# A change to a kernel

A Trainium2 kernel in raw Bass. Each change is traced through the code before it is run; then its result is given, and at the end why.

## The inputs

The reference program's inputs, by name, type and shape:

~~~text
x: float32 [8, 128, 256]
ctx_2048: float32 [8, 128, 256]
mask_BxS2_bf1: bool [8, 128]
L0_xattn_Wq: float32 [256, 256]
L0_xattn_bq: float32 [256]
L0_xattn_Wkv: float32 [256, 512]
L0_xattn_bkv: float32 [512]
L0_xattn_Wp: float32 [256, 256]
L0_xattn_bp: float32 [256]
L0_ffn_gate_w: float32 [8, 256]
L0_ffn_gate_proj_w: float32 [8, 176, 256]
L0_ffn_up_proj_w: float32 [8, 176, 256]
L0_ffn_down_proj_w: float32 [8, 256, 176]
L0_ffn_shared_gate_proj_w: float32 [704, 256]
L0_ffn_shared_up_proj_w: float32 [704, 256]
L0_ffn_shared_down_proj_w: float32 [256, 704]
L0_ffn_shared_expert_gate_w: float32 [1, 256]
L1_ffn_gate_weight: float32 [32, 256]
L1_ffn_gate_up_proj: float32 [32, 192, 256]
L1_ffn_down_proj: float32 [32, 256, 96]
L1_ffn_similarity: float32 [32, 32]
L2_xattn_ln_w: float32 [256]
L2_xattn_ln_b: float32 [256]
L2_xattn_wq: float32 [2048, 256]
L2_xattn_wq_scale: float32 []
L2_xattn_q_in_scale: float32 [256]
L2_xattn_wqx: float32 [2048, 256]
L2_xattn_wqx_scale: float32 []
L2_xattn_qx_in_scale: float32 [256]
L2_xattn_wk: float32 [1024, 256]
L2_xattn_wk_scale: float32 []
L2_xattn_k_in_scale: float32 [256]
L2_xattn_wv: float32 [1024, 256]
L2_xattn_wv_scale: float32 []
L2_xattn_v_in_scale: float32 [256]
L2_xattn_w_kv_x: float32 [2048, 256]
L2_xattn_qln_w: float32 [128]
L2_xattn_qln_b: float32 [128]
L2_xattn_kln_w: float32 [128]
L2_xattn_kln_b: float32 [128]
L2_xattn_qxln_w: float32 [128]
L2_xattn_qxln_b: float32 [128]
L2_xattn_kxln_w: float32 [128]
L2_xattn_kxln_b: float32 [128]
L2_xattn_wproj: float32 [256, 4096]
L2_xattn_proj_w_scale: float32 []
L2_xattn_proj_in_scale: float32 []
L2_xattn_proj_smooth: float32 [4096]
L2_ffn_Wg: float32 [8, 256, 256]
L2_ffn_Wu: float32 [8, 256, 256]
L2_ffn_Wd: float32 [8, 256, 256]
L2_ffn_Wr: float32 [256, 8]
L2_ffn_temperature: float32 [1]
L3_xattn_Wq: float32 [256, 256]
L3_xattn_Wk: float32 [256, 64]
L3_xattn_Wv: float32 [256, 64]
L3_xattn_Wo: float32 [256, 256]
L3_ffn_router_weight: float32 [64, 256]
L3_ffn_gate_up_proj: float32 [64, 256, 192]
L3_ffn_down_proj: float32 [64, 96, 256]
~~~

## The kernel

This version passes the check below. Parts that the changes do not touch are left out, as marked.

~~~python
from contextlib import ExitStack
import numpy as np
import concourse.bass as bass
from concourse import mybir
F32 = mybir.dt.float32
BF16 = mybir.dt.bfloat16
I16 = mybir.dt.int16
I32 = mybir.dt.int32
U8 = mybir.dt.uint8
U32 = mybir.dt.uint32
ALU = mybir.AluOpType
ACT = mybir.ActivationFunctionType
AX = mybir.AxisListType.X
P = 128
D = 256
KD = D // P
B = 8
T = B * P
LN_EPS = 1e-5
HALF = 512
class Program:
    def __init__(self, nc, ctx, dram, out):
        self.nc, self.ctx, self.dram, self.out = nc, ctx, dram, out
        self.sems = []
    def sem(self, name):
        self.sems.append(self.nc.alloc_semaphore(name=name))
        return self.sems[-1]
    def credit(self, eng, sem, n):
        cell = self.credits[:, self.n_credits:self.n_credits + 1]
        self.n_credits += 1
        if eng is self.nc.scalar:
            eng.activation(cell, self.ident[:, 0:1], ACT.Copy).then_inc(sem, n)
        else:
            eng.memset(cell, 0.0).then_inc(sem, n)
    def sb(self, name, shape, dt=F32):
        return self.ctx.enter_context(self.nc.sbuf_tensor(name, shape, dt))
# ... lines 37 to 42 left out
    ch, rest_in = Chain(pool, pg.sem("l2_split_steps")), pg.sem("l2_rest_in")
    pool.wait_ge(pg.l2_w_in, 16 * 3)
    for half, sets in enumerate((((K_, 0, 1), (Q_, 1024, 2)), ((V_, 0, 1), (QX, 1024, 2)))):
# ... lines 46 to 48 left out
        for which, base, n in sets:
# ... lines 50 to 61 left out
    pg.sems = []
# ... lines 63 to 65 left out
    pg.x = pg.sb("x_res", [P, B, D])
    pg.xn = pg.sb("x_norm", [P, B, D])
    pg.xnT = pg.sb("x_normT", [P, KD, T])
    pg.ident = pg.sb("ident", [P, P])
    pg.identb = pg.sb("identb", [P, P], BF16)
    pg.credits, pg.n_credits = pg.sb("credits", [P, 64]), 0
    pg.ctxt = pg.sb("ctx_tok", [P, B, D])
    pg.ctxT = pg.sb("ctxT", [P, KD, T])
    x_in, id0, id1, c_in, c_tr, c_ev = (pg.sem(n) for n in ("x_in", "id_zero", "id_set", "ctx_in", "ctx_turned", "ctx_kept"))
    with ExitStack() as st:
        ps = [st.enter_context(nc.psum_tensor(f"su_ps{i}", [P, HALF], F32)) for i in range(4)]
# ... lines 77 to 106 left out
def norm(pg, name, src, to_zero=None, raw_in=None):
# ... lines 108 to 110 left out
        pg.l2_w3 = pg.sb("l2_w3", [P, 3, KD, 6144], BF16)
        pg.l2_wx = pg.sb("l2_wx", [P, KD, 2048])
        pg.l2_in_scale = pg.sb("l2_in_scale", [P, 4 * KD])
        pg.l2_raw = raw_in.enter_context(nc.sbuf_tensor("l2_raw", [P, KD, 3072], F32))
        pg.l2_w_in = pg.nc.alloc_semaphore(name="l2_w_in")
# ... lines 116 to 120 left out
        rs = st.enter_context(nc.sbuf_tensor(f"{name}_rs", [P, 3, B], F32))
        ps = [st.enter_context(nc.psum_tensor(f"{name}_ps{i}", [P, HALF], F32)) for i in range(4)]
# ... lines 123 to 174 left out
def experts(pg, name, n_chunks, slots, body, weights, scratch, tiles, segments, pool_prog=None):
    nc = pg.nc
    moving = isinstance(tiles, int)
    w_in = [pg.sem(f"{name}_w_in{j}") for j in range(slots)]
    route_in = [pg.sem(f"{name}_route_in{j}") for j in range(2)]
    gu_done, silu_done, mul_done, h_done, slot_free, added = (
        pg.sem(f"{name}_{n}") for n in ("gu_done", "silu_done", "mul_done", "h_done", "slot_free", "added"))
    def loop(eng, start, count, step):
        def one(base, i=None):
# ... lines 184 to 196 left out
        def sb(n, shape, dt=F32):
            return st.enter_context(nc.sbuf_tensor(f"{name}_{n}", shape, dt))
# ... lines 199 to 208 left out
            def rows(at, n):
                return scratch[bass.ds(at, n), :].unsqueeze(1).to_broadcast([n, P // n, T])
# ... lines 211 to 300 left out
        self.eng, self.sem, self.n, self.base = eng, sem, 0, 0
    def add(self, ins):
        self.n += 1
        ins.then_inc(self.sem, 1)
    def wait(self):
        self.eng.wait_ge(self.sem, self.base + self.n)
    def link(self, ins):
        self.add(ins)
        self.wait()
def router(pg, name, E, rows, w_key, scratch, allocate, pool_prog, act_prog, vector_prog, pe_prog=None, sp_prog=None, slots=None):
# ... lines 311 to 314 left out
    r.name, r.E, r.pg = name, E, pg
    r.w_in, r.logits, r.steps, r.route, r.turned, r.kept, r.stored, r.consts, r.act_done, r.vec_done, r.pe_done, r.const_steps, r.const_in = (
        pg.sem(f"{name}_{s}") for s in ("w_in", "logits", "steps", "route", "turned", "kept", "stored", "consts",
                                        "act_done", "vec_done", "pe_done", "const_steps", "const_in"))
    with ExitStack() as st:
        def sb(m, shape, dt=F32):
            return st.enter_context(nc.sbuf_tensor(f"{name}_{m}", shape, dt))
        def psum(m, shape, dt=F32):
            return st.enter_context(nc.psum_tensor(f"{name}_{m}", shape, dt))
        n_logits = pg.dram[w_key].shape[2]
        r.w = sb("w", [P, KD, n_logits])
        r.io = sb("iota", [P, E])
# ... lines 327 to 329 left out
        r.at = sb("at", [P, B, 8], U32)
# ... lines 331 to 407 left out
        r.one = sb("one", [P, 2, B, E])
# ... lines 409 to 420 left out
    nc, E, K, S = pg.nc, 32, 8, 4
    THRESHOLD = 0.5
    def allocate(r, sb, psum):
        r.one = sb("one", [P, B, K, E])
# ... lines 425 to 433 left out
        r.rows = [psum(f"rows{i}", [P, HALF]) for i in range(2)]
# ... lines 435 to 469 left out
        one = r.one[:].rearrange("p b k e -> p (b k) e")
# ... lines 471 to 486 left out
        top, keep, kept_w, moved_w, seen = flat
# ... lines 488 to 512 left out
        r.one = sb("one", [P, 2, B, E])
# ... lines 514 to 556 left out
def carried(eng, body):
    body(0, 0, False, True)
    with eng.Fori(0, (B - 2) // 2) as i:
        body(i * 2 + 1, 1, True, True)
        body(i * 2 + 2, 0, True, True)
    body(B - 1, 1, True, True)
    body(B, 0, True, False)
def is_last(b):
    return isinstance(b, int) and b == B - 1
def behind(step, k, b, u, old, new, count):
    if k >= 0 and new:
        step(b, u, k)
    if k < 0 and old:
        step(b - 1, 1 - u, k + count)
def attention_l1(pg):
    nc, H, C = pg.nc, 8, 16
# ... lines 573 to 575 left out
    const, masks, qm_in, cb_in, vz_in, scores, maxed, nm_turned, augmented, shifted, exped, pv, recip, scaled, added = (
        pg.sem(f"l1x_{m}") for m in sems)
    with ExitStack() as st:
        def sb(m, shape, dt=F32):
            return st.enter_context(nc.sbuf_tensor(f"l1x_{m}", shape, dt))
        def psum(m, shape, dt=F32):
            return st.enter_context(nc.psum_tensor(f"l1x_{m}", shape, dt))
# ... lines 583 to 589 left out
        nm = sb("nm", [P, 2, KD, P])
        qa = sb("qa", [P, 2, D])
        pT = sb("pT", [P, 2, 4, KD, D])
        rec = sb("rec", [P, D])
        on = sb("on", [P, 2, D])
        ring = [psum(f"r{i}", [P, 2, 2 * D]) for i in range(3)]
        nmT = psum("nmT", [P, 2 * D])
        po = psum("po", [P, 2, D])
        block = st.enter_context(nc.Block())
        split = (slice(0, 1), slice(1, B))
        uses = []
        slot_of = {}
# ... lines 602 to 607 left out
        def freed(eng, kind, q, pr):
            u = slot_of[kind, q, pr]
            if u >= 3:
                k, q0, p0 = uses[u - 3]
                eng.wait_ge(maxed if k == "s" else exped, 2 * q0 + p0 + 1)
            return ring[u % 3]
        @block.gpsimd
        def _(pool):
# ... lines 616 to 618 left out
            for par in range(2):
                for j in range(4):
                    rows = slice(32 * j, 32 * j + 32)
                    g.affine_select(out=quarter[rows, par:par + 1], in_=quarter[rows, par:par + 1],
                                    compare_op=(ALU.is_gt if par == 0 else ALU.is_ge), fill=0.0,
                                    base=(C if par == 0 else -C), pattern=[[0, 1]],
# ... lines 625 to 636 left out
            for b in range(B):
                pool.wait_ge(scaled, b + 1)
                g.tensor_tensor(pg.x[:, b, :], pg.x[:, b, :], on[:, b % 2, :], ALU.add).then_inc(added, 1)
        @block.tensor
        def _(pe):
            def score(q, pr):
                b, par = divmod(q, 2)
                ps = freed(pe, "s", q, pr)
# ... lines 645 to 647 left out
                for mh in range(2):
                    for jj in range(2):
                        rows = slice(32 * (2 * pr + jj), 32 * (2 * pr + jj) + 32)
                        last = nc.tensor.matmul(ps[:, jj, mh * D:(mh + 1) * D], qm[rows, par, b, mh * P:(mh + 1) * P], cb[rows, par, b, :],
                                                start=True, stop=True)
                last.then_inc(scores, 1)
            def turn_max(q):
                pe.wait_ge(maxed, 2 * q + 2)
                if q >= 1:
                    pe.wait_ge(augmented, q)
                for mh in range(2):
                    last = nc.tensor.transpose(nmT[:, mh * P:(mh + 1) * P], nm[:, q % 2, mh, :], pg.ident[:])
                last.then_inc(nm_turned, 1)
            def shift(q, pr):
                b, par = divmod(q, 2)
                ps = freed(pe, "t", q, pr)
                if pr == 0:
                    pe.wait_ge(augmented, q + 1)
                for nh in range(2):
                    for jj in range(2):
                        rows = slice(32 * (2 * pr + jj), 32 * (2 * pr + jj) + 32)
                        last = nc.tensor.matmul(ps[:, jj, nh * D:(nh + 1) * D], cb[rows, par, b, nh * P:(nh + 1) * P], qa[rows, par, :],
                                                start=True, stop=True)
                last.then_inc(shifted, 1)
            def value(q):
                b, par = divmod(q, 2)
                pe.wait_ge(exped, 2 * q + 2)
                if par == 0 and b >= 1:
                    pe.wait_ge(scaled, b)
                if q == 0:
                    pe.wait_ge(vz_in, 2 + 2 + 2 * KD)
                for nh in range(KD):
                    for what in range(2):
                        for j in range(4):
                            rows = slice(32 * j, 32 * j + 32)
# ... lines 683 to 685 left out
                last.then_inc(pv, 1)
# ... lines 687 to 699 left out
        def _(act):
            act.wait_ge(masks, 2)
            for half in split:
                for par in range(2):
                    nc.scalar.activation(cb[:, par, half, :], pg.ctxt[:, half, :], ACT.Identity, scale=own[:, par:par + 1],
                                         bias=other[:, par:par + 1]).then_inc(cb_in, 1)
            for q in range(Q):
                for pr in range(2):
                    act.wait_ge(shifted, 2 * q + pr + 1)
                    if q >= 2:
                        act.wait_ge(pv, q - 1)
                    ps = ring[slot_of["t", q, pr] % 3]
                    nc.scalar.activation(pT[:, q % 2, 2 * pr:2 * pr + 2].rearrange("p j k n -> p (j k n)"),
                                         ps[:].rearrange("p j n -> p (j n)"), ACT.Exp).then_inc(exped, 1)
        @block.vector
        def _(dve):
# ... lines 716 to 719 left out
            for half in split:
                for par in range(2):
                    v.tensor_scalar(qm[:, par, half, :], pg.xn[:, half, :], quarter[:, par:par + 1], None, ALU.mult).then_inc(qm_in, 1)
            def top(q, pr):
                par = q % 2
                z = C * (1 - par)
                ps = ring[slot_of["s", q, pr] % 3]
                out = nm[:, par].rearrange("p m (j r) -> p j m r", r=32)[:, 2 * pr:2 * pr + 2, :, z]
                dve.wait_ge(scores, 2 * q + pr + 1)
                v.tensor_reduce(out, ps[:].rearrange("p j (m n) -> p j m n", m=2), AX, ALU.max, negate=True).then_inc(maxed, 1)
            def augment(q):
                b, par = divmod(q, 2)
                dve.wait_ge(nm_turned, q + 1)
                if q >= 2:
                    dve.wait_ge(shifted, 2 * (q - 1))
                if q == 0:
                    dve.wait_ge(qm_in, 4)
                v.tensor_tensor(qa[:, par, :], nmT[:, 0:D], qm[:, par, b, :], ALU.add).then_inc(augmented, 1)
            def scale(b):
                dve.wait_ge(pv, 2 * b + 2)
                v.reciprocal(rec[:], po[:, 1, :]).then_inc(recip, 1)
                dve.wait_ge(recip, b + 1)
                if b >= 2:
                    dve.wait_ge(added, b - 1)
                v.tensor_tensor(on[:, b % 2, :], po[:, 0, :], rec[:], ALU.mult).then_inc(scaled, 1)
            for i in range(Q + 3):
                if i < Q:
                    top(i, 0)
                if i >= 4 and i % 2 == 0:
                    scale((i - 4) // 2)
                if 0 <= i - 1 < Q:
                    augment(i - 1)
                if i < Q:
# ... lines 753 to 953 stand in the diff
    ch.link(v.tensor_scalar(step, step, 2.0 ** -6, 256.0, ALU.max, ALU.min))
    ch.link(v.scalar_tensor_tensor(out=wide, in0=step, scalar=1.5 * 2.0 ** 20, in1=z, op0=ALU.mult, op1=ALU.add))
    return v.scalar_tensor_tensor(out=out, in0=step, scalar=-1.5 * 2.0 ** 20, in1=wide, op0=ALU.mult, op1=ALU.add)
LNW, LNB, IN_SCALE, AFFINE, SMOOTH = 0, KD, 2 * KD, 2 * KD + 4 * KD, 2 * KD + 4 * KD + 8
N_COLS = SMOOTH + 32
Q_, QX, K_, V_ = range(4)
def attention_l2(pg):
    nc, G, DH = pg.nc, 8, 128
    U = 4
    W = U * DH
    SCALE = 1.0 / np.sqrt(DH)
    norm(pg, "l2xm", pg.xn)
    outer = ExitStack()
    with outer:
        def ob(m, shape, dt=F32):
            return outer.enter_context(nc.sbuf_tensor(f"l2x_{m}", shape, dt))
        wp = ob("wp", [P, 32, D], BF16)
# ... lines 971 to 973 left out
        cols_in, lnt, inverse, divided, steps, rounded, wp_kept = (
            pg.sem(f"l2q_{m}") for m in ("cols_in", "ln_affine", "inverse", "divided", "steps", "rounded", "wp_kept"))
        wp_in = [pg.sem(f"l2q_wp_in{i}") for i in range(2)]
        with ExitStack() as st:
            def sb(m, shape, dt=F32):
                return st.enter_context(nc.sbuf_tensor(f"l2q_{m}", shape, dt))
# ... lines 980 to 986 left out
            jobs = [(k, j) for k in range(KD) for j in range(4)]
            @block.sync
            def _(sp):
                sp.dma_start(cols[:], pg.dram["l2_cols"]).then_inc(cols_in, 16)
                sp.dma_start(scales[:], pg.dram["l2_scales"].unsqueeze(0).to_broadcast([P, 6])).then_inc(cols_in, 16)
                for q in range(16):
                    if q >= 2:
                        sp.wait_ge(wp_kept, q - 1)
                    sp.dma_start(wps[:, q % 2], pg.dram["l2_wp"][:, 2 * q:2 * q + 2, :]).then_inc(wp_in[q % 2], 16)
            @block.scalar
            def _(act):
                act.wait_ge(cols_in, 32)
                for k in range(KD):
                    nc.scalar.activation(lnT[:, k, :], pg.xnT[:, k, :], ACT.Identity, scale=cols[:, LNW + k:LNW + k + 1],
                                         bias=cols[:, LNB + k:LNB + k + 1]).then_inc(lnt, 1)
                act.wait_ge(inverse, 1)
                act.wait_ge(lnt, KD)
                for n, (k, j) in enumerate(jobs):
# ... lines 1005 to 1007 left out
                    nc.scalar.activation(z[:, n % 2], lnT[:, k, :], ACT.Copy, scale=rin[:, c:c + 1]).then_inc(divided, 1)
            @block.gpsimd
            def _(pool):
                def keep(q):
                    pool.wait_ge(wp_in[q % 2], 16 * (q // 2) + 16)
                    nc.gpsimd.tensor_copy(wp[:, 2 * q:2 * q + 2, :], wps[:, q % 2]).then_inc(wp_kept, 1)
# ... lines 1014 to 1017 left out
            def _(dve):
                ch = Chain(dve, steps)
                dve.wait_ge(cols_in, 32)
                nc.vector.reciprocal(rin[:], cols[:, IN_SCALE:IN_SCALE + 4 * KD]).then_inc(inverse, 1)
# ... lines 1022 to 1031 left out
        with ExitStack() as st:
            def sb(m, shape, dt=F32):
                return st.enter_context(nc.sbuf_tensor(f"l2x_{m}", shape, dt))
            def psum(m, shape, dt=F32):
                return st.enter_context(nc.psum_tensor(f"l2x_{m}", shape, dt))
# ... lines 1037 to 1040 left out
            half = sb("half", [P, 5, U])
            mv = sb("mv", [P, 4, U, 2])
            bn = sb("bn", [P, 4, U, 6])
            rs = sb("rs", [P, 4, 3, U])
            kT = sb("kT", [P, 2, G, P])
            qT = sb("qT", [P, 2, 4, U, P])
            v = pg.xnT
            mx = sb("mx", [P, 2, U])
            sm = sb("sm", [P, 2, U])
            rsm = sb("rsm", [P, 2, U])
            p, pT = (pg.xn[:, 4 * i:4 * i + 4, :].rearrange("p (i a) (c n) -> p i (a c) n", a=2, c=2) for i in range(2))
# ... lines 1052 to 1056 left out
            pr = [psum(f"pr{i}", [P, U, DH]) for i in range(2)]
            tr = psum("tr", [P, U, P])
            s_ps = [psum(f"s{i}", [P, U, P]) for i in range(2)]
            pt = psum("pt", [P, U, P])
            o_ps = psum("o", [P, U, P])
# ... lines 1062 to 1114 left out
            def _(pe):
                def fn(pi, ai, zi):
                    for t in range(8):
                        if pi is not None and t < 8:
# ... lines 1119 to 1121 left out
                            if side == 0 or 2 <= t < 6:
                                src = xq[:, (K_, K_, Q_, Q_, Q_, Q_, V_, V_)[t] if side == 0 else QX]
# ... lines 1124 to 1245 left out
                            nc.vector.tensor_reduce(mx[:, a % 2, :], s_ps[a % 2][:], AX, ALU.max, negate=True).then_inc(s["maxed"], 1)
# ... lines 1247 to 1273 left out
def attention_l0(pg):
    nc, H, C = pg.nc, 16, 16
    R = 3 * C
    outer = ExitStack()
    with outer:
        def ob(m, shape, dt=F32):
            return outer.enter_context(nc.sbuf_tensor(f"l0x_{m}", shape, dt))
        qT = ob("qT", [R, H, T], BF16)
        kT = ob("kT", [R, H, T], BF16)
# ... lines 1283 to 1286 left out
        wo = ob("wo", [P, KD, D])
# ... lines 1288 to 1290 left out
            def sb(m, shape, dt=F32):
                return st.enter_context(nc.sbuf_tensor(f"l0p_{m}", shape, dt))
            wq = sb("wq", [P, KD, D])
            wkv = sb("wkv", [P, KD, 2 * D])
            bias = sb("bias", [P, 3, D])
# ... lines 1296 to 1413 left out
            def sb(m, shape, dt=F32):
                return st.enter_context(nc.sbuf_tensor(f"l0m_{m}", shape, dt))
            def psum(m, shape, dt=F32):
                return st.enter_context(nc.psum_tensor(f"l0m_{m}", shape, dt))
            mx = sb("mx", [P, 4])
            bias = sb("bias", [P, 4])
            pf = sb("pf", [P, 4, T])
            pi = sb("pi", [P, 4, T], BF16)
            pT = sb("pT", [P, 4, B, P], BF16)
            sm = sb("sm", [P, 2, H])
            rs = sb("rs", [P, 2, H])
            on = sb("on", [P, 2, D])
            oT = sb("oT", [P, 2, KD, P])
# ... lines 1427 to 1454 left out
                def score(n):
                    b, h = divmod(n, H)
                    if n >= 3:
                        pe.wait_ge(s["exped"], n - 2)
                    for g in range(2):
                        last = nc.tensor.matmul(s_ps[n % 3][:, g * HALF:(g + 1) * HALF], qT[:, h, b * P:(b + 1) * P],
                                                kT[:, h, g * HALF:(g + 1) * HALF], start=True, stop=True)
                    last.then_inc(s["scores"], 1)
                def value(n):
                    b, h = divmod(n, H)
                    pe.wait_ge(moved[n % 4], 16 * (n // 4) + 16)
                    if h == 0 and b >= 1:
                        pe.wait_ge(s["scaled"], b)
                    for k in range(B):
                        last = nc.tensor.matmul(o_ps[:, h * C:(h + 1) * C], pT[:, n % 4, k, :], v[:, k, h * C:(h + 1) * C],
                                                start=(k == 0), stop=(k == B - 1))
                    last.then_inc(s["pv"], 1)
                def turn_output(b):
                    pe.wait_ge(s["scaled"], b + 1)
                    if b >= 1:
                        pe.wait_ge(s["added"], b)
                    for k in range(KD):
                        last = nc.tensor.transpose(f_ps[:, k * P:(k + 1) * P], on[:, b % 2, k * P:(k + 1) * P], pg.ident[:])
                    last.then_inc(s["o_turned"], 1)
                def output(b):
                    pe.wait_ge(s["o_kept"], 2 * b + 2)
                    for k in range(KD):
                        last = nc.tensor.matmul(f_ps[:, D:2 * D], oT[:, b % 2, k, :], wo[:, k, :], start=(k == 0), stop=(k == KD - 1))
                    last.then_inc(s["out"], 1)
# ... lines 1484 to 1494 left out
                def exps(n):
                    b, h = divmod(n, H)
                    act.wait_ge(s["biased"], n + 1)
                    if n >= 4:
                        act.wait_ge(s["rounded"], n - 3)
                    if h == 0 and b >= 2:
                        act.wait_ge(s["scaled"], b - 1)
                    nc.scalar.activation(pf[:, n % 4, :], s_ps[n % 3][:], ACT.Exp, scale=sq[:, b, h:h + 1], bias=bias[:, n % 4:n % 4 + 1],
                                         accum_out=sm[:, b % 2, h:h + 1]).then_inc(s["exped"], 1)
                def keep_output(b):
                    act.wait_ge(s["o_turned"], b + 1)
                    for k in range(KD):
                        nc.scalar.activation(oT[:, b % 2, k, :], f_ps[:, k * P:(k + 1) * P], ACT.Copy, scale=sv[:, k:k + 1]).then_inc(s["o_kept"], 1)
# ... lines 1508 to 1514 left out
                def top(n):
                    dve.wait_ge(s["scores"], n + 1)
                    if n >= 4:
                        dve.wait_ge(s["biased"], n - 3)
                    nc.vector.tensor_reduce(mx[:, n % 4:n % 4 + 1], s_ps[n % 3][:], AX, ALU.max).then_inc(s["maxed"], 1)
# ... lines 1520 to 1524 left out
                def scale(b):
                    dve.wait_ge(s["exped"], H * b + H)
                    nc.vector.reciprocal(rs[:, b % 2], sm[:, b % 2]).then_inc(s["recip"], 1)
                    dve.wait_ge(s["recip"], b + 1)
                    dve.wait_ge(s["pv"], H * b + H)
                    nc.vector.tensor_tensor(on[:, b % 2, :].rearrange("p (h c) -> p h c", c=C), o_ps[:, 0:D].rearrange("p (h c) -> p h c", c=C),
                                            rs[:, b % 2].unsqueeze(2).to_broadcast([P, H, C]), ALU.mult).then_inc(s["scaled"], 1)
                def add(b):
                    dve.wait_ge(s["out"], b + 1)
                    nc.vector.tensor_tensor(pg.x[:, b, :], pg.x[:, b, :], f_ps[:, D:2 * D], ALU.add).then_inc(s["added"], 1)
# ... lines 1535 to 1543 left out
def moe_l3(pg, xw, rows):
# ... lines 1545 to 1552 left out
    w_in = [pg.sem(f"l3m_w_in{i}") for i in range(LOADS)]
    gathered = [pg.sem(f"l3m_gathered{i}") for i in range(AHEAD)]
    put = [pg.sem(f"l3m_put{i}") for i in range(NY)]
    back = [pg.sem(f"l3m_back{i}") for i in range(B)]
    with ExitStack() as st:
        def sb(m, shape, dt=F32):
            return st.enter_context(nc.sbuf_tensor(f"l3m_{m}", shape, dt))
# ... lines 1560 to 1565 left out
        mask = sb("mask", [P, B, E], BF16)
# ... lines 1567 to 1570 left out
        before = sb("before", [P, P], BF16)
# ... lines 1572 to 1592 left out
        ps = [st.enter_context(nc.psum_tensor(f"l3m_ps{i}", [P, HALF], F32)) for i in range(8)]
# ... lines 1594 to 1729 left out
        def _(dve):
# ... lines 1731 to 1734 left out
            v.tensor_tensor(ex[:], lg, small[:, 0, :].unsqueeze(2).to_broadcast(wide), ALU.subtract).then_inc(s["shifted"], 1)
# ... lines 1736 to 1766 left out
            for r in range(rounds):
                top = v.max(lst[:, 8 * r:8 * r + 8], kb[:, r % 2, :])
# ... lines 1769 to 1771 left out
            top.then_inc(s["listed"], 1)
# ... lines 1773 to 1799 left out
            for t in range(B):
                dve.wait_ge(back[t], 16)
# ... lines 1802 to 1805 left out
def program(nc, dram, out):
    with ExitStack() as ctx:
        pg = Program(nc, ctx, dram, out)
        setup(pg)
        def scratch(name, rows):
            return nc.dram_tensor(name, (rows, T), F32, kind="Internal").ap()
        l3_rows = nc.dram_tensor("l3_rows", (8 * T + 4 * P, D), F32, kind="Internal").ap()
        pg.zero_row = pg.sb("zero_row", [P, D])
        pg.rows_zeroed = nc.alloc_semaphore(name="l3_rows_zeroed")
# ... lines 1815 to 1842 left out
def halves(w):
    return w.reshape(2, 128, w.shape[1]).transpose(1, 0, 2)
def ffn_chunks(gate, up, down, group, per):
# ... lines 1846 to 1851 left out
    gu = gu.transpose(0, 4, 3, 1, 2).reshape(-1, 128, 512)
    return np.concatenate([gu, d], 2)
def layout(v):
    a = {"x": v["x"], "ctx": v["ctx_2048"]}
    a["l0_wq"], a["l0_wkv"], a["l0_wp"] = (halves(v[f"L0_xattn_{n}"]) for n in ("Wq", "Wkv", "Wp"))
    a["l0_bias"] = np.stack([v["L0_xattn_bq"], v["L0_xattn_bkv"][:256], v["L0_xattn_bp"]])
    a["l0_bv"] = v["L0_xattn_bkv"][256:].reshape(2, 128).T
    pad = np.zeros((64, 256), np.float32)
    shared = [np.concatenate([w, pad])[None] for w in
              (v["L0_ffn_shared_gate_proj_w"], v["L0_ffn_shared_up_proj_w"], v["L0_ffn_shared_down_proj_w"].T)]
    a["l0_router"] = halves(np.concatenate([v["L0_ffn_gate_w"], v["L0_ffn_shared_expert_gate_w"]]).T)
    a["l0_ffn"] = np.concatenate([
        ffn_chunks(*shared, 1, 128),
        ffn_chunks(v["L0_ffn_gate_proj_w"], v["L0_ffn_up_proj_w"], v["L0_ffn_down_proj_w"].transpose(0, 2, 1), 8, 16)])
    a["l1_router"] = halves(v["L1_ffn_gate_weight"].T)
    a["l1_sim"] = v["L1_ffn_similarity"]
    w = v["L1_ffn_gate_up_proj"]
    a["l1_ffn"] = ffn_chunks(w[:, :96], w[:, 96:], v["L1_ffn_down_proj"].transpose(0, 2, 1), 4, 32)
    a["l2_router"] = halves(v["L2_ffn_Wr"])
    a["l2_temp"] = v["L2_ffn_temperature"]
    a["l2_ffn"] = ffn_chunks(v["L2_ffn_Wg"].transpose(0, 2, 1), v["L2_ffn_Wu"].transpose(0, 2, 1), v["L2_ffn_Wd"], 8, 16)
    a["l3_router"] = halves(v["L3_ffn_router_weight"].T)
    cols = [v["L2_xattn_ln_w"].reshape(2, 128), v["L2_xattn_ln_b"].reshape(2, 128)]
    cols += [v[f"L2_xattn_{n}_in_scale"].reshape(2, 128) for n in ("q", "qx", "k", "v")]
    cols += [v[f"L2_xattn_{n}ln_{c}"][None] for n in ("q", "qx", "k", "kx") for c in "wb"]
    cols += [v["L2_xattn_proj_smooth"].reshape(32, 128)]
    a["l2_cols"] = np.concatenate(cols).T
    a["l2_scales"] = np.stack([v["L2_xattn_wq_scale"], v["L2_xattn_wqx_scale"], v["L2_xattn_wk_scale"], v["L2_xattn_wv_scale"],
                               v["L2_xattn_proj_in_scale"], v["L2_xattn_proj_w_scale"]]).reshape(6)
    kv = v["L2_xattn_w_kv_x"]
    a["l2_w"] = halves(np.concatenate([v["L2_xattn_wk"], v["L2_xattn_wq"], v["L2_xattn_wv"], v["L2_xattn_wqx"]]).T)
# ... lines 1883 to 1892 stand in the diff
    a["l3_moe"] = np.concatenate([gu, down], 2).reshape(16, 4, 128, 640).transpose(0, 2, 1, 3).reshape(16, 128, 2560)
    return a
def kernel(**inputs):
    import concourse.bacc as bacc
    from concourse.bass_utils import run_bass_kernel_spmd
    nc = bacc.Bacc("TRN2", target_bir_lowering=False, num_devices=1)
    arrays, dram = {}, {}
    for name, a in layout({k: np.asarray(v) for k, v in inputs.items()}).items():
        a = np.ascontiguousarray(a)
        arrays[f"in_{name}"] = a
        dram[name] = nc.dram_tensor(f"in_{name}", a.shape, mybir.dt.from_np(a.dtype), kind="ExternalInput").ap()
    out = nc.dram_tensor("out", (B, P, D), F32, kind="ExternalOutput").ap()
    program(nc, dram, out)
    r = run_bass_kernel_spmd(nc, [arrays], core_ids=[0])
    return r.results[0]["out"]
~~~

## The check

Each version is built for the chip and then run in the instruction-level simulator with its race detector on. The run must end, and the outputs must be finite and agree with the reference within bounds. A version can fail by a data race, a semaphore race, a deadlock, NaN or inf, wrong values, a read of memory that it has not written, or a refusal by the build. The simulator fills memory that was never written with NaN and refuses most reads of bytes that still belong to an earlier tile.

## Change 1, to the kernel above

~~~diff
--- before.py
+++ after.py
@@ -753,201 +753,256 @@
                     top(i, 1)
 def attention_l3(pg):
     nc, G, J, C = pg.nc, 4, 4, 16
-    FMAX = float(np.finfo(np.float32).max)
-    names = ("w_in", "mask_in", "mask_step", "limits", "rel", "slopes", "proj", "proj_kept", "v_done", "v_kept", "scores", "biased", "steps", "maxed",
-             "exped", "p_turned", "p_kept", "pv", "scaled", "o_turned", "o_kept", "out", "added", "recips")
+    POS, HERE, MASKED, MAXIMUM = C, C + 1, C + 2, C + 3
+    FAR = -1e37
+    names = ("w_in", "mask_in", "places", "slopes", "zeroed", "ones_in", "steps", "q_aug", "k_aug", "proj", "proj_kept", "v_done", "v_kept",
+             "scores", "maxed", "nm_turned", "augmented", "shifted", "exped", "pv", "o_read", "o_back", "recip", "scaled", "o_turned", "o_kept",
+             "out", "added")
     s = {m: pg.sem(f"l3x_{m}") for m in names}
     with ExitStack() as st:
         def sb(m, shape, dt=F32):
             return st.enter_context(nc.sbuf_tensor(f"l3x_{m}", shape, dt))
         def psum(m, shape, dt=F32):
             return st.enter_context(nc.psum_tensor(f"l3x_{m}", shape, dt))
-        wq = sb("wq", [P, KD, G * P])
-        wk = sb("wk", [P, KD, G * P])
+        wq = sb("wq", [P, KD, J * P])
+        wk = sb("wk", [P, KD, P])
         wv = sb("wv", [P, KD, G * C])
         wo = sb("wo", [P, KD, D])
         mask = sb("mask", [P, T], U8)
-        lim = sb("lim", [P, T])
-        rel = sb("rel", [P, P])
-        slope = sb("slope", [P, G * J, P])
-        v = sb("v", [P, B, G * C])
-        qT = sb("qT", [P, 2, G, P])
-        kT = sb("kT", [P, 2, G, J, P])
-        sc = sb("sc", [P, 2, J, P])
-        p = sb("p", [P, G, J, P])
-        pT = sb("pT", [P, 2, J, P])
-        mx = sb("mx", [P, 2, J])
-        sm = sb("sm", [P, 2, G, J])
-        rs = sb("rs", [P, 2, G, J])
+        some = sb("some", [P, B])
+        place = sb("place", [P, P])
+        slope = sb("slope", [P, J])
+        sel = sb("sel", [P, 32])
+        coef = sb("coef", [P, 3])
+        across = sb("across", [P, P])
+        qaug = sb("qaug", [P, J, P])
+        kaug = sb("kaug", [P, T])
+        qT = sb("qT", [P, J, T])
+        kT = sb("kT", [P, T])
+        v = sb("v", [P, B, G, 2 * C])
+        nm = sb("nm", [P, 2, J, P])
+        qa = sb("qa", [P, 2, J, P])
+        pT = sb("pT", [P, 2, G, J * P])
+        oS = sb("oS", [P, 2, J * P])
+        rs = sb("rs", [P, J, G])
         on = sb("on", [P, 2, D])
         oT = sb("oT", [P, 2, KD, P])
-        pr = [psum(f"pr{i}", [P, G, P]) for i in range(2)]
-        s_ps = [psum(f"s{i}", [P, J, P]) for i in range(2)]
-        t_ps = [psum(f"t{i}", [P, J, P]) for i in range(2)]
-        o_ps = psum("o", [P, 512])
-        f_ps = psum("f", [P, 512])
+        ring = [psum(f"r{i}", [P, 2, J * P]) for i in range(2)]
+        nmT, po, bk, f = (psum(m, [P, J * P]) for m in ("nmT", "po", "bk", "f"))
+        banks = [ring[0][:, 0], ring[0][:, 1], ring[1][:, 0], ring[1][:, 1], nmT[:], po[:], bk[:], f[:]]
         block = st.enter_context(nc.Block())
+        jobs = [("q", 0, j) for j in range(J)] + [("k", 0, 0), ("k", 1, 0)] + [("q", 1, j) for j in range(J)]
+        kept_after = []
+        for what, half, j in jobs:
+            kept_after.append((kept_after[-1] if kept_after else 0) + (4 if what == "k" else 1))
+        uses = [(kind, q, pr) for i in range(B + 1) for kind, q in (("s", i), ("t", i - 1)) if 0 <= q < B for pr in range(2)]
+        slot_of = {u: n for n, u in enumerate(uses)}
+        def pair(kind, q, pr):
+            return ring[slot_of[kind, q, pr] % 2]
+        def freed(eng, kind, q, pr):
+            u = slot_of[kind, q, pr]
+            if u >= 2:
+                k, q0, p0 = uses[u - 2]
+                eng.wait_ge(s["maxed"] if k == "s" else s["exped"], 2 * q0 + p0 + 1)
+            return pair(kind, q, pr)
+        def tile(b):
+            return slice(b * P, (b + 1) * P)
+        def rows(g):
+            return slice(32 * g, 32 * g + 32)
         @block.sync
         def _(sp):
-            for m, t in (("l3_wq", wq), ("l3_wk", wk), ("l3_wv", wv), ("l3_wo", wo)):
+            for m, t in (("l3_wv", wv), ("l3_wq", wq), ("l3_wk", wk), ("l3_wo", wo)):
                 sp.dma_start(t[:], pg.dram[m]).then_inc(s["w_in"], 16)
-            sp.dma_start(mask[:], pg.dram["mask"].rearrange("b t -> (b t)").unsqueeze(0).to_broadcast([P, T])).then_inc(s["mask_in"], 16)
         @block.gpsimd
         def _(pool):
-            nc.gpsimd.iota(rel[:], [[1, P]], 0, -1, allow_small_or_imprecise_dtypes=True).then_inc(s["rel"], 1)
-            nc.gpsimd.memset(kT[:], 0.0).then_inc(s["rel"], 1)
-            pool.wait_ge(s["rel"], 2)
+            g_ = nc.gpsimd
+            g_.iota(place[:], [[1, P]], 0, 0, allow_small_or_imprecise_dtypes=True).then_inc(s["places"], 1)
             base = np.float32(2.0 ** (-8.0 / (G * J)))
-            for h in range(G * J):
-                nc.gpsimd.tensor_scalar(slope[:, h, :], rel[:], float(base ** np.float32(h + 1)), None, ALU.mult).then_inc(s["slopes"], 1)
+            for g in range(G):
+                for j in range(J):
+                    g_.memset(slope[rows(g), j:j + 1], float(base ** np.float32(g * J + j + 1))).then_inc(s["slopes"], 1)
+            g_.memset(v[:], 1.0).then_inc(s["ones_in"], 1)
+            g_.memset(nm[:], 0.0).then_inc(s["zeroed"], 1)
         @block.tensor
         def _(pe):
             pe.wait_ge(s["w_in"], 64)
             for t in range(B):
                 for k in range(KD):
-                    last = nc.tensor.matmul(s_ps[0][:].rearrange("p j n -> p (j n)")[:, t * 64:(t + 1) * 64],
-                                            pg.ctxT[:, k, t * P:(t + 1) * P], wv[:, k, :], start=(k == 0), stop=(k == KD - 1))
+                    last = nc.tensor.matmul(banks[7][:, t * G * C:(t + 1) * G * C], pg.ctxT[:, k, tile(t)], wv[:, k, :],
+                                            start=(k == 0), stop=(k == KD - 1))
             last.then_inc(s["v_done"], 1)
-            def project(b):
-                pe.wait_ge(s["proj_kept"], b * 2 + 2)
-                for n, (w, src) in enumerate(((wq, pg.xnT), (wk, pg.ctxT))):
-                    for g in range(G):
-                        for k in range(KD):
-                            last = nc.tensor.matmul(pr[n][:, g, :], w[:, k, g * P:(g + 1) * P], src[:, k, bass.ds(b * P, P)],
-                                                    start=(k == 0), stop=(k == KD - 1))
-                    last.then_inc(s["proj"], 1)
-            def score(b, u, g):
-                pe.wait_ge(s["biased"], b * G + g + 1)
-                nc.tensor.matmul(s_ps[g % 2][:], qT[:, u, g, :], kT[:, u, g], start=True, stop=True).then_inc(s["scores"], 1)
-            def turn(b, u, g):
-                pe.wait_ge(s["exped"], b * G + g + 3)
-                pe.wait_ge(s["p_kept"], b * G + g + 3)
+            for n, (what, half, j) in enumerate(jobs):
+                if n == 7:
+                    pe.wait_ge(s["v_kept"], 1)
+                elif n >= 8:
+                    pe.wait_ge(s["proj_kept"], kept_after[n - 8])
+                w, src = (wq[:, :, tile(j)], pg.xnT) if what == "q" else (wk[:], pg.ctxT)
+                for k in range(KD):
+                    last = nc.tensor.matmul(banks[n % 8], w[:, k, :], src[:, k, half * HALF:(half + 1) * HALF], start=(k == 0), stop=(k == KD - 1))
+                last.then_inc(s["proj"], 1)
+            def score(b, pr):
+                ps = freed(pe, "s", b, pr)
+                if b == 0 and pr == 0:
+                    pe.wait_ge(s["proj_kept"], kept_after[-1])
                 for j in range(J):
-                    last = nc.tensor.transpose(t_ps[g % 2][:, j, :], p[:, g, j, :], pg.ident[:])
-                last.then_inc(s["p_turned"], 1)
-            def value(b, u, g):
-                pe.wait_ge(s["p_kept"], b * G + g + 5)
-                if g == 0:
-                    pe.wait_ge(s["scaled"], b + 1)
+                    for jj in range(2):
+                        g = 2 * pr + jj
+                        last = nc.tensor.matmul(ps[:, jj, tile(j)], qT[rows(g), j, tile(b)], kT[rows(g), tile(b)], start=True, stop=True)
+                last.then_inc(s["scores"], 1)
+            def turn_max(b):
+                pe.wait_ge(s["maxed"], 2 * b + 2)
+                if b >= 1:
+                    pe.wait_ge(s["augmented"], b)
                 for j in range(J):
-                    h = g * J + j
-                    last = nc.tensor.matmul(o_ps[:, h * C:(h + 1) * C], pT[:, g % 2, j, :],
-                                            v[:, bass.ds(b, 1), g * C:(g + 1) * C].rearrange("p o c -> p (o c)"), start=True, stop=True)
+                    last = nc.tensor.transpose(nmT[:, tile(j)], nm[:, b % 2, j, :], pg.ident[:])
+                last.then_inc(s["nm_turned"], 1)
+            def shift(b, pr):
+                ps = freed(pe, "t", b, pr)
+                pe.wait_ge(s["augmented"], b + 1)
+                for jj in range(2):
+                    g = 2 * pr + jj
+                    last = nc.tensor.matmul(ps[:, jj, :], kT[rows(g), tile(b)], qa[rows(g), b % 2].rearrange("p j q -> p (j q)"), start=True, stop=True)
+                last.then_inc(s["shifted"], 1)
+            def value(b):
+                pe.wait_ge(s["exped"], 2 * b + 2)
+                if b >= 1:
+                    pe.wait_ge(s["o_read"], b)
+                for g in range(G):
+                    last = nc.tensor.matmul(po[rows(g), :], v[:, b, g, :], pT[:, b % 2, g, :], start=True, stop=True)
                 last.then_inc(s["pv"], 1)
-            def turn_output(b, u):
-                pe.wait_ge(s["scaled"], b + 2)
-                pe.wait_ge(s["added"], b + 1)
+            def turn_back(b):
+                pe.wait_ge(s["o_read"], b + 1)
+                if b >= 1:
+                    pe.wait_ge(s["scaled"], b)
+                for j in range(J):
+                    last = nc.tensor.transpose(bk[:, tile(j)], oS[:, b % 2, tile(j)], pg.ident[:])
+                last.then_inc(s["o_back"], 1)
+            def turn_output(b):
+                pe.wait_ge(s["scaled"], b + 1)
+                if b >= 1:
+                    pe.wait_ge(s["added"], b)
                 for k in range(KD):
-                    last = nc.tensor.transpose(f_ps[:, k * P:(k + 1) * P], on[:, u, k * P:(k + 1) * P], pg.ident[:])
+                    last = nc.tensor.transpose(f[:, tile(k)], on[:, b % 2, tile(k)], pg.ident[:])
                 last.then_inc(s["o_turned"], 1)
-            def output(b, u):
+            def output(b):
                 pe.wait_ge(s["o_kept"], b + 1)
                 for k in range(KD):
-                    last = nc.tensor.matmul(f_ps[:, D:2 * D], oT[:, u, k, :], wo[:, k, :], start=(k == 0), stop=(k == KD - 1))
+                    last = nc.tensor.matmul(f[:, D:2 * D], oT[:, b % 2, k, :], wo[:, k, :], start=(k == 0), stop=(k == KD - 1))
                 last.then_inc(s["out"], 1)
-            def body(b, u, old, new):
-                if new:
-                    pe.wait_ge(s["proj_kept"], b * 2 + 4)
-                for g in range(G):
-                    if new:
-                        score(b, u, g)
-                    behind(turn, g - 2, b, u, old, new, G)
-                    if old and g == 3:
-                        turn_output(b - 1, 1 - u)
-                    if new and g == 1 and not is_last(b):
-                        project(b + 1)
-                    behind(value, g - 3, b, u, old, new, G)
-                    if old and g == 3:
-                        output(b - 1, 1 - u)
-            pe.wait_ge(s["v_kept"], 1)
-            project(0)
-            carried(nc.tensor, body)
+            for i in range(B + 3):
+                if i < B:
+                    score(i, 0)
+                if 0 <= i - 1 < B:
+                    turn_max(i - 1)
+                if i < B:
+                    score(i, 1)
+                if 0 <= i - 2 < B:
+                    value(i - 2)
+                if 0 <= i - 3 < B:
+                    turn_output(i - 3)
+                if 0 <= i - 1 < B:
+                    shift(i - 1, 0)
+                    shift(i - 1, 1)
+                if 0 <= i - 2 < B:
+                    turn_back(i - 2)
+                if 0 <= i - 3 < B:
+                    output(i - 3)
         @block.scalar
         def _(act):
-            act.wait_ge(s["rel"], 2)
+            act.dma_start(mask[:], pg.dram["mask"].rearrange("b t -> (b t)").unsqueeze(0).to_broadcast([P, T])).then_inc(s["mask_in"], 16)
+            act.wait_ge(s["ones_in"], 1)
             act.wait_ge(s["v_done"], 1)
-            nc.scalar.activation(v[:].rearrange("p b c -> p (b c)"), s_ps[0][:].rearrange("p j n -> p (j n)"), ACT.Copy).then_inc(s["v_kept"], 1)
-            act.wait_ge(s["v_kept"], 1)
-            pg.credit(nc.scalar, s["proj_kept"], 2)
-            def queries(b, u):
-                act.wait_ge(s["proj"], b * 2 + 1)
-                nc.scalar.activation(qT[:, u], pr[0][:], ACT.Copy, scale=0.25).then_inc(s["proj_kept"], 1)
-            def keys(b, u):
-                act.wait_ge(s["proj"], b * 2 + 2)
-                for j in range(J):
-                    rows = slice(32 * j, 32 * j + 32)
-                    last = nc.scalar.activation(kT[rows, u, :, j, :], pr[1][rows], ACT.Copy)
-                last.then_inc(s["proj_kept"], 1)
-            def exps(b, u, g):
-                act.wait_ge(s["maxed"], b * G + g + 1)
-                act.wait_ge(s["p_kept"], b * G + g + 1)
-                for j in range(J):
-                    last = nc.scalar.activation(p[:, g, j, :], sc[:, g % 2, j, :], ACT.Exp, bias=mx[:, g % 2, j:j + 1],
-                                                accum_out=sm[:, u, g, j:j + 1])
-                last.then_inc(s["exped"], 1)
-            def keep_output(b, u):
+            nc.scalar.activation(v[:, :, :, 0:C], banks[7].rearrange("p (b g c) -> p b g c", b=B, c=C), ACT.Copy).then_inc(s["v_kept"], 1)
+            def exps(b, pr):
+                act.wait_ge(s["shifted"], 2 * b + pr + 1)
+                if b >= 2:
+                    act.wait_ge(s["pv"], b - 1)
+                nc.scalar.activation(pT[:, b % 2, 2 * pr:2 * pr + 2, :], pair("t", b, pr)[:], ACT.Exp).then_inc(s["exped"], 1)
+            def read_output(b):
+                act.wait_ge(s["pv"], b + 1)
+                if b >= 2:
+                    act.wait_ge(s["o_back"], b - 1)
+                nc.scalar.activation(oS[:, b % 2, :], po[:], ACT.Copy).then_inc(s["o_read"], 1)
+            def keep_output(b):
                 act.wait_ge(s["o_turned"], b + 1)
-                nc.scalar.activation(oT[:, u].rearrange("p k n -> p (k n)"), f_ps[:, 0:D], ACT.Copy).then_inc(s["o_kept"], 1)
-            def body(b, u, old, new):
-                for g in range(G):
-                    if old and g == 3:
-                        keep_output(b - 1, 1 - u)
-                    if new:
-                        exps(b, u, g)
-                    if new and g == 1 and not is_last(b):
-                        queries(b + 1, 1 - u)
-                    if new and g == 2 and not is_last(b):
-                        keys(b + 1, 1 - u)
-            queries(0, 0)
-            keys(0, 0)
-            carried(nc.scalar, body)
+                if b >= 2:
+                    act.wait_ge(s["out"], b - 1)
+                nc.scalar.activation(oT[:, b % 2].rearrange("p k n -> p (k n)"), f[:, 0:D], ACT.Copy).then_inc(s["o_kept"], 1)
+            for i in range(1, B + 3):
+                if 0 <= i - 2 < B:
+                    read_output(i - 2)
+                if 0 <= i - 3 < B:
+                    keep_output(i - 3)
+                if 0 <= i - 1 < B:
+                    exps(i - 1, 0)
+                    exps(i - 1, 1)
         @block.vector
         def _(dve):
-            pg.credit(nc.vector, s["biased"], 2)
-            pg.credit(nc.vector, s["p_kept"], 4)
-            pg.credit(nc.vector, s["exped"], 2)
-            pg.credit(nc.vector, s["scaled"], 1)
-            pg.credit(nc.vector, s["added"], 1)
+            vec, ch = nc.vector, Chain(dve, s["steps"])
+            ch.link(vec.tensor_reduce(sel[:], pg.ident[:].rearrange("p (g r) -> p r g", r=32), AX, ALU.add))
+            ch.add(vec.tensor_tensor(coef[:, 0:1], sel[:, HERE:HERE + 1], sel[:, MAXIMUM:MAXIMUM + 1], ALU.add))
+            ch.add(vec.tensor_scalar(coef[:, 1:2], sel[:, HERE:HERE + 1], -1.0, None, ALU.mult))
+            ch.link(vec.tensor_scalar(coef[:, 2:3], sel[:, MASKED:MASKED + 1], -FAR, None, ALU.mult))
+            dve.wait_ge(s["places"], 1)
+            dve.wait_ge(s["slopes"], G * J)
+            ch.link(vec.tensor_scalar(across[:], place[:], coef[:, 1:2], sel[:, POS:POS + 1], ALU.mult, ALU.add))
+            for j in range(J):
+                ch.add(vec.tensor_scalar(qaug[:, j, :], across[:], slope[:, j:j + 1], sel[:, MASKED:MASKED + 1], ALU.mult, ALU.add))
+            ch.wait()
+            def keep(n):
+                what, half, j = jobs[n]
+                dve.wait_ge(s["proj"], n + 1)
+                if what == "q":
+                    ps = banks[n % 8].rearrange("p (b q) -> p b q", q=P)
+                    vec.scalar_tensor_tensor(out=qT[:, j, half * HALF:(half + 1) * HALF].rearrange("p (b q) -> p b q", q=P), in0=ps, scalar=0.25,
+                                             in1=qaug[:, j:j + 1, :].to_broadcast([P, HALF // P, P]), op0=ALU.mult, op1=ALU.add).then_inc(s["proj_kept"], 1)
+                else:
+                    for i in range(4):
+                        b = 4 * half + i
+                        vec.scalar_tensor_tensor(out=kT[:, tile(b)], in0=banks[n % 8][:, tile(i)], scalar=some[:, b:b + 1], in1=kaug[:, tile(b)],
+                                                 op0=ALU.mult, op1=ALU.add).then_inc(s["proj_kept"], 1)
             dve.wait_ge(s["mask_in"], 16)
-            nc.vector.tensor_scalar(lim[:], mask[:], -1.0, FMAX, ALU.add, ALU.mult).then_inc(s["mask_step"], 1)
-            dve.wait_ge(s["mask_step"], 1)
-            nc.vector.scalar_tensor_tensor(out=lim[:], in0=mask[:], scalar=FMAX, in1=lim[:], op0=ALU.mult, op1=ALU.add).then_inc(s["mask_step"], 1)
-            dve.wait_ge(s["mask_step"], 2)
-            dve.wait_ge(s["slopes"], G * J)
-            def scores(b, u, g):
-                n = b * G + g
-                dve.wait_ge(s["scores"], n + 1)
-                dve.wait_ge(s["exped"], n + 1)
-                nc.vector.tensor_tensor(sc[:, g % 2], s_ps[g % 2][:], slope[:, g * J:(g + 1) * J, :], ALU.add).then_inc(s["biased"], 1)
-                dve.wait_ge(s["biased"], n + 3)
-                nc.vector.tensor_tensor(sc[:, g % 2], sc[:, g % 2], lim[:, bass.ds(b * P, P)].unsqueeze(1).to_broadcast([P, J, P]),
-                                        ALU.min).then_inc(s["steps"], 1)
-                dve.wait_ge(s["steps"], n + 1)
-                nc.vector.tensor_reduce(mx[:, g % 2, :], sc[:, g % 2], AX, ALU.max, negate=True).then_inc(s["maxed"], 1)
-            def keep(b, u, g):
-                dve.wait_ge(s["p_turned"], b * G + g + 1)
-                nc.vector.tensor_copy(pT[:, g % 2], t_ps[g % 2][:]).then_inc(s["p_kept"], 1)
-            def scale(b, u):
-                dve.wait_ge(s["exped"], b * G + G + 2)
-                nc.vector.reciprocal(rs[:, u], sm[:, u]).then_inc(s["recips"], 1)
-                dve.wait_ge(s["recips"], b + 1)
-                dve.wait_ge(s["pv"], b * G + G)
-                nc.vector.tensor_tensor(on[:, u, :].rearrange("p (h c) -> p h c", c=C), o_ps[:, 0:D].rearrange("p (h c) -> p h c", c=C),
-                                        rs[:, u].rearrange("p g j -> p (g j)").unsqueeze(2).to_broadcast([P, G * J, C]), ALU.mult).then_inc(s["scaled"], 1)
-            def add(b, u):
+            mask3, kaug3 = (a[:].rearrange("p (b k) -> p b k", k=P) for a in (mask, kaug))
+            ch.add(vec.tensor_reduce(some[:], mask3, AX, ALU.max))
+            ch.link(vec.tensor_scalar(kaug[:], mask[:], -1.0, coef[:, 2:3], ALU.add, ALU.mult))
+            ch.link(vec.tensor_scalar(across[:], place[:], sel[:, POS:POS + 1], coef[:, 0:1], ALU.mult, ALU.add))
+            ch.link(vec.tensor_tensor(kaug3, kaug3, across[:].unsqueeze(1).to_broadcast([P, B, P]), ALU.add))
+            ch.link(vec.tensor_tensor(kaug3, kaug3, some[:].unsqueeze(2).to_broadcast([P, B, P]), ALU.mult))
+            for n in range(len(jobs)):
+                keep(n)
+            dve.wait_ge(s["zeroed"], 1)
+            def top(b, pr):
+                dve.wait_ge(s["scores"], 2 * b + pr + 1)
+                out = nm[:, b % 2].rearrange("p j (g r) -> p g j r", r=32)[:, 2 * pr:2 * pr + 2, :, MAXIMUM]
+                vec.tensor_reduce(out, pair("s", b, pr)[:].rearrange("p g (j k) -> p g j k", k=P), AX, ALU.max, negate=True).then_inc(s["maxed"], 1)
+            def augment(b):
+                dve.wait_ge(s["nm_turned"], b + 1)
+                if b >= 2:
+                    dve.wait_ge(s["shifted"], 2 * (b - 1))
+                vec.tensor_tensor(qa[:, b % 2], nmT[:].rearrange("p (j q) -> p j q", q=P), qT[:, :, tile(b)], ALU.add).then_inc(s["augmented"], 1)
+            def scale(b):
+                dve.wait_ge(s["o_back"], b + 1)
+                back = bk[:].rearrange("p (j g r) -> p j g r", g=G, r=32)
+                vec.reciprocal(rs[:], back[:, :, :, C]).then_inc(s["recip"], 1)
+                dve.wait_ge(s["recip"], b + 1)
+                if b >= 2:
+                    dve.wait_ge(s["o_turned"], b - 1)
+                vec.tensor_tensor(on[:, b % 2, :].rearrange("p (g j c) -> p j g c", g=G, c=C), back[:, :, :, 0:C],
+                                  rs[:].unsqueeze(3).to_broadcast([P, J, G, C]), ALU.mult).then_inc(s["scaled"], 1)
+            def add(b):
                 dve.wait_ge(s["out"], b + 1)
-                xb = pg.x[:, bass.ds(b, 1), :].rearrange("p o d -> p (o d)")
-                nc.vector.tensor_tensor(xb, xb, f_ps[:, D:2 * D], ALU.add).then_inc(s["added"], 1)
-            def body(b, u, old, new):
-                for g in range(G):
-                    if old and g == 3:
-                        scale(b - 1, 1 - u)
-                    if new:
-                        scores(b, u, g)
-                    behind(keep, g - 2, b, u, old, new, G)
-                    if old and g == 3:
-                        add(b - 1, 1 - u)
-            carried(nc.vector, body)
+                vec.tensor_tensor(pg.x[:, b, :], pg.x[:, b, :], f[:, D:2 * D], ALU.add).then_inc(s["added"], 1)
+            for i in range(B + 4):
+                if 0 <= i - 3 < B:
+                    scale(i - 3)
+                if 0 <= i - 4 < B:
+                    add(i - 4)
+                if i < B:
+                    top(i, 0)
+                if 0 <= i - 1 < B:
+                    augment(i - 1)
+                if i < B:
+                    top(i, 1)
 def quantize(nc, ch, z, step, wide, out):
     v = nc.vector
     ch.link(v.tensor_scalar(step.bitcast(I16), z.bitcast(I16), 0x7F80, None, ALU.bitwise_and))
@@ -1883,10 +1938,11 @@
     a["l2_wx"] = halves(kv.T)
     a["l2_wp"] = v["L2_xattn_wproj"].T.reshape(32, 128, 256).transpose(1, 0, 2)
     a["mask"] = v["mask_BxS2_bf1"].view(np.uint8)
-    def head_blocks(w, repeat):
-        w = np.concatenate([w.reshape(256, -1, 1, 16), np.zeros((256, w.shape[1] // 16, 1, 16), np.float32)], 3)
-        return halves(np.repeat(w, repeat, 2).reshape(256, -1))
-    a["l3_wq"], a["l3_wk"] = head_blocks(v["L3_xattn_Wq"], 1), head_blocks(v["L3_xattn_Wk"], 4)
+    def head_blocks(w, order):
+        w = w.reshape(256, -1, 16)[:, order]
+        return halves(np.concatenate([w, np.zeros_like(w)], 2).reshape(256, -1))
+    a["l3_wq"] = head_blocks(v["L3_xattn_Wq"], [4 * g + j for j in range(4) for g in range(4)])
+    a["l3_wk"] = head_blocks(v["L3_xattn_Wk"], list(range(4)))
     a["l3_wv"], a["l3_wo"] = halves(v["L3_xattn_Wv"]), halves(v["L3_xattn_Wo"])
     gu = v["L3_ffn_gate_up_proj"].reshape(64, 2, 128, 192).transpose(0, 2, 1, 3).reshape(64, 128, 384)
     down = np.concatenate([v["L3_ffn_down_proj"], np.zeros((64, 32, 256), np.float32)], 1)
~~~

### Trace

1. Hunks in order.
- Hunk 1 rewrites `attention_l3`. New semaphores include places, zeroed, ones_in, steps, nm_turned, augmented, shifted, o_read, o_back, recip. New SBUF: some, place, slope, sel, coef, across, qaug, kaug, qT [P,4,1024], kT, v [P,8,4,32], nm, qa, pT, oS, rs. PSUM: two 2-bank `ring` tensors plus nmT, po, bk, f, which is 8 banks, also aliased as `banks`. `carried`, the credits and their offsets go; static loops replace them. The mask DMA moves to the ScalarE queue.
- Hunk 2: `head_blocks` reorders the Wq heads to (j, g) and no longer repeats Wk.

2. Shapes. Wq has 16 heads padded to 32 columns: 512 = `J * P`; tile j holds heads 4g+j at rows 32g. Wk has 4 heads, 128 = `P`. Rows POS=16, HERE=17, MASKED=18, MAXIMUM=19 lie in the zero padding. `po[rows(g), :]` takes 32 partitions from `v[:, b, g, :]` (32 columns), 512 wide, one bank.

3. Projection. `kept_after` = 1,2,3,4,8,12,13,14,15,16. Jobs 0 to 6 use banks 0 to 6. Job 7 overwrites `banks[7]` behind `v_kept`, the ScalarE copy of V. Job 8 (bank 0) waits `proj_kept` 1, job 9 (bank 1) waits 2. `keep(n)` waits `proj` n+1. `score(0, 0)` waits `proj_kept` 16, so every projection bank is read and qT, kT are complete before ring, nmT, po, bk, f are reused. The V copy waits `ones_in`; `value(0)` follows the `v_kept` wait on TensorE.

4. VectorE setup. `sel` is linked before `coef`; the link on `coef[:, 2:3]` waits for count 4, covering all three columns. `across` waits `places` and `slopes` 16. `ch.wait()` after the four `qaug` writes precedes the rewrite of `across`. `some` is added, and the `kaug` link covers it. All `kaug3` steps are linked before `keep`. `dve.wait_ge(s["zeroed"], 1)` precedes `top`. Every first read has its writer.

5. Ring slots. `uses`: s0 at 0,1; s1 at 2,3; t0 at 4,5; s2 at 6,7; t1 at 8,9; s7 at 26,27; t6 at 28,29; t7 at 30,31. The slot is always `ring[pr]`. TensorE order s(i,0), s(i,1), t(i-1,0), t(i-1,1) matches. `score(1,0)` waits `maxed` 1, `shift(0,0)` waits `maxed` 3 (top(1,0)), `score(2,0)` waits `exped` 1, `shift(7,1)` waits `exped` 14 (exps(6,1)). Row tiles g = 2pr and 2pr+1 write `ps[:, jj]`, separate banks. Can a write from another row tile follow into the same bank? ring[0] sees only g=0,1 in banks jj=0,1, ring[1] only g=2,3, so each bank keeps one row tile.

6. Deadlock, trip i=4. TensorE: score(4,0) needs exps(2,0), ScalarE trip 3; turn_max(3) needs top(3,1), augment(2), VectorE trip 3; value(2) needs exps(2,1) and read_output(1), trip 3; turn_output(1) needs scale(1) and add(0), the first two calls of VectorE trip 4. scale(1) needs turn_back(1), TensorE trip 3; add(0) needs output(0), TensorE trip 3. shift(3,·) needs top(4,·) and augment(3), which need score(4,·) and turn_max(3), earlier in this trip. turn_back(2) needs read_output(2), which needs value(2). output(1) needs keep_output(1), which needs turn_output(1). Last trips: TensorE i=10 runs turn_output(7), output(7); ScalarE i=10 keep_output(7); VectorE i=11 add(7). No cycle forms.

7. Does `top` overwrite `nm[:, b % 2]` while `turn_max(b-2)` reads it? augment(b-2) waits `nm_turned` b-1 in VectorE trip b-1, ahead of top(b,0). nmT rewrite waits `augmented` b. `qa[:, b % 2]` waits `shifted` 2(b-1), both shifts of b-2. `pT` waits `pv` b-1. `po` waits `o_read` b. `oS` waits `o_back` b-1. `bk` waits `scaled` b. `on` waits `o_turned` b-1, `oT` waits `out` b-1. Each buffer has its guard.

8. Bank `f`. turn_output(b) waits `added` b, so the VectorE read of `f[:, D:2 * D]` is done. The ScalarE read of `f[:, 0:D]` for b-1 is covered by the `o_kept` wait in output(b-1), earlier on TensorE. output(b) waits `o_kept` b+1; add(b) waits `out` b+1. Three engines take the bank in turn.

9. Does `vec.reciprocal(rs[:], ...)` in scale(b) overwrite the single `rs` that scale(b-1)'s multiply reads on the same engine? It waits `o_back` b+1; turn_back(b) waited `scaled` b, incremented by that multiply. The order holds through TensorE. Within scale, `recip` b+1 orders write before read.

10. Semaphore counts. `proj_kept`, `maxed`, `exped`, `slopes` each have one producing engine; the Trainium skill, "PSUM — Partial Sum Buffer", states strict FIFO queues for ScalarE, VectorE and GpSimdE and in-order completion of matmuls. `w_in` is waited at the full 64, `mask_in` at 16 with one DMA. `slopes` is waited at its total.

11. Values. qaug row 16 = slope, row 17 = -slope·qpos, row 18 = 1, row 19 = 0. kaug row 16 = kpos, rows 17 and 19 = 1, row 18 = (mask-1)·1e37. The product adds slope·(k-q), equal to the old `slope` from `iota` with channel step -1, plus -1e37 on masked keys; other rows get -1·0, finite. `nm` holds -max at column 32g+19; the transpose puts it in row 19 of `qa`, met by the 1 in kT. Exp of at most about 0 is finite. For a fully masked block `some` = 0 zeroes kT, including row 19: scores 0, exp 1, uniform weights, as the old clamp to -FMAX gave. Otherwise the maximum key gives the sum a term near 1, so the reciprocal is finite. Columns 16 to 31 of `v` are ones, so `back[:, :, :, C]` is the sum; `on` is laid out (g j c), head 4g+j, the old order. Slope terms up to about 90 cancel in fp32 with error near 1e-5.

12. Operand legality. GpSimd touches only SBUF; its memsets start at partitions 0, 32, 64, 96, like the `affine_select` slices. Each VectorE instruction has at most one PSUM tensor input, and all SBUF inputs start at partition 0. Matmul operands at `rows(g)` share their start partition; the Trainium skill, "TensorE: Matmul & The Clock Gate", allows tile positions 0/32/64/96 for rows and for output columns, which covers `po[rows(3), :]`. The two pointer scalars of each `tensor_scalar` are both fp32. Every matmul output stays within one bank. `some` reduces uint8 into fp32 on an engine computing in fp32.

13. SBUF. New buffers per partition: wq 4, wk 1, wv 0.5, wo 2, mask 1, qaug 2, kaug 4, qT 16, kT 4, v 4, nm 4, qa 4, pT 16, oS 4, on 2, oT 2, small about 1.2: about 72 KiB, against about 67 KiB before. The growth is about 5 KiB.

14. Weighing. No race, cycle or value fault is found. The riskiest new access is the reuse of all eight projection banks by the attention loop, closed by `pe.wait_ge(s["proj_kept"], kept_after[-1])`; next is the single `rs`, closed by `pe.wait_ge(s["scaled"], b)` in `turn_back`. A build refusal on space or on an operand form remains the residual risk. The forecast is a pass.

Verdict before the run: it passes the check (chance of passing: 66 in 100).

### Result

The version failed with a data race.

~~~text
RaceCondition: Serialization hazard (Pool instruction with Q7 core 2 writing SBUF partitions 32-47 then Pool instruction with Q7 core 0 writing SBUF partitions 32-47): the earlier instruction is Pool instruction #1292 and engine Pool is only synchronized with Pool instructions through #1291 when the current instruction issues; two Q7 cores both reading, or both writing, the same 16 SBUF partitions at the same time can corrupt data and hang the Pool engine (seen on trn2 hardware). Make the Pool engine wait for the earlier instruction's completion before it issues the current one.
Earlier instruction:
I-15783 :  PL Iota out=[dt.float32@l3x_place_set:[[128, 128], [1, 128]]] pattern=[[1, 128]] base=0 channel_multiplier=0  update:S[l3x_places]++1
Current instruction:
I-15788 :  PL Memset out=[dt.float32@l3x_slope_set+128:[[4, 32], [1, 1]]] mode=Const constant=1043662066  update:S[l3x_slopes]++1
~~~

## Trying a fix

The iota on `place` is Pool instruction #1292, and Pool is synchronized only through #1291. Q7 cores are counted from the operand's start partition, so the iota's core 2 writes partitions 32-47. The change's new `g_.memset(slope[rows(g), j:j + 1], ...)` at g=1 starts at partition 32, so its core 0 writes the same 16 partitions with no wait between. Step 12 checked only the start partitions' legality. A wait on `places` before the memsets is needed.

The same slip follows in reverse: slope memsets use cores 0 and 1 in every quadrant, then `g_.memset(v[:], 1.0)` uses core 2 on partitions 32-47. A wait for all sixteen `slopes` closes it. The slope memsets agree among themselves, as do `v` and `nm`.

~~~diff
--- before.py
+++ after.py
@@ -818,8 +818,10 @@
             g_ = nc.gpsimd
             g_.iota(place[:], [[1, P]], 0, 0, allow_small_or_imprecise_dtypes=True).then_inc(s["places"], 1)
+            pool.wait_ge(s["places"], 1)
             base = np.float32(2.0 ** (-8.0 / (G * J)))
             for g in range(G):
                 for j in range(J):
                     g_.memset(slope[rows(g), j:j + 1], float(base ** np.float32(g * J + j + 1))).then_inc(s["slopes"], 1)
+            pool.wait_ge(s["slopes"], G * J)
             g_.memset(v[:], 1.0).then_inc(s["ones_in"], 1)
             g_.memset(nm[:], 0.0).then_inc(s["zeroed"], 1)
~~~

Both places where the core-to-partition mapping changes now have a wait for every earlier instruction concerned. The waited counts, 1 and 16, come from instructions already issued on Pool, so no cycle can form, and no buffer or increment is added. The remaining risk is a second fault in the attention loop that the early Pool message hid, such as a race or a wrong value. The traced guards there hold, so a pass is likely. Chance of passing: 82 in 100.

The patched version passed the check.

The run confirms that the patched version passes; it was not run on a chip. The patch cures the fault with real completion waits and leaves the change intact. It gives up the overlap of the iota with the `slope` memsets, the four at g=0 included, which keep the iota's cores, and of those memsets with the `v` memset. No run tested either wait alone. The printed lines show no other place to mend.

## Why change 1 failed

The deciding rule comes from the message: two Q7 cores that both read, or both write, the same 16 SBUF partitions at the same time are a hazard, even in different tensors, so Pool must wait for the earlier instruction's completion; here both write. The Trainium skill, "GPSIMD Engine Reference", agrees that consecutive Pool instructions are no barrier between cores. Before the change the Pool writes of `attention_l3` all covered 128 partitions, so each core kept its own, and `pool.wait_ge(s["rel"], 2)` stood after the iota. The message reports corruption and hangs on trn2.

The trace in hindsight. No step visited the order inside the Pool block. Step 12 came closest: "its memsets start at partitions 0, 32, 64, 96, like the `affine_select` slices". It tested legality only and leaned on passing code whose surrounding waits are not printed. Step 10 cited "strict FIFO queues for ScalarE, VectorE and GpSimdE" for semaphore counts only, and its count for `slopes` stands because that is waited at its total; for GpSimdE the order holds per Q7 core only, so it does not order one core's writes against another's. Step 1 listed the removed credits but not the removed `pool.wait_ge(s["rel"], 2)`. It also calls the semaphore `steps` new, though the old `names` already has it; this had no bearing.

Step 14's "No race" is therefore false. Step 13's old total recounts to about 66.3 KiB, so growth is about 5.5 KiB; this had no bearing. The patched version passed, so the run showed no second fault behind this one.

To carry over. When two GpSimd compute instructions both write, or both read, the same 16 SBUF partitions from different start partitions, so that different Q7 cores serve them (a 128-partition write and a later `rows(1)` slice), check for a Pool wait that covers the earlier one's completion, even if other instructions stand between them or the tensors differ. `memset` slices that share no partitions, such as `rows(0)` and `rows(1)`, need none for this hazard. List any Pool self-wait that the diff removes.
